# A change to a kernel

A Trainium2 kernel in raw Bass. Each change is traced through the code before it is run; then its result is given, and at the end why.

## The inputs

From the reference program:

~~~python
kernel_name = 'mk_conv_seq_d4_conv_nchw512_r2_6983b7'
~~~

The reference program's inputs, by name, type and shape:

~~~text
x: float32 [8, 256, 32, 32]
L0_conv_w_proj: float32 [256, 768]
L0_conv_b_proj: float32 [768]
L0_conv_w_out: float32 [256, 256]
L0_conv_b_out: float32 [256]
L1_conv_gn_w: float32 [256]
L1_conv_gn_b: float32 [256]
L1_conv_wq: float32 [256, 256]
L1_conv_bq: float32 [256]
L1_conv_wk: float32 [256, 256]
L1_conv_bk: float32 [256]
L1_conv_wv: float32 [256, 256]
L1_conv_bv: float32 [256]
L1_conv_wo: float32 [256, 256]
L1_conv_bo: float32 [256]
L2_conv_f_w: float32 [256, 256]
L2_conv_f_b: float32 [256]
L2_conv_g_w: float32 [256, 256]
L2_conv_g_b: float32 [256]
L2_conv_h_w: float32 [256, 256]
L2_conv_h_b: float32 [256]
L2_conv_o_w: float32 [256, 256]
L2_conv_o_b: float32 [256]
L3_conv_w_qk: float32 [256, 256]
L3_conv_b_qk: float32 [256]
L3_conv_w_v: float32 [256, 256]
L3_conv_b_v: float32 [256]
L3_conv_mix_weight: float32 [2, 32]
L3_conv_w_out: float32 [256, 256]
L3_conv_bn_weight: float32 [256]
L3_conv_bn_bias: float32 [256]
~~~

## The kernel

This version passes the check below. Parts that the changes do not touch are left out, as marked.

~~~python
from contextlib import ExitStack
import concourse.bass as bass
from concourse import mybir
F32 = mybir.dt.float32
F32R = mybir.dt.float32r
ALU = mybir.AluOpType
ACT = mybir.ActivationFunctionType
X = mybir.AxisListType.X
P = 128
B = 8
C = 256
N = 1024
CT = C // P
NT = N // P
HALF = N // 2
HEADS = 8
D = C // HEADS
G = P // D
NG = HEADS // G
IMAX = 96
NMAX = 2 * NT
K0 = IMAX + NMAX
HT = NT // 2
SEG = D // HT
UNITS = [(g, half) for g in range(NG) for half in range(2)]
SUMMED = 5
SUMMED_LAST = 6
DEPTH = 4
SLOTS = 3
WIN = 16
POOLED = 16
N2 = POOLED * POOLED
def summed(g, half):
    return SUMMED_LAST if (g, half) == UNITS[-1] else SUMMED
def adder(g, half, jt, pair):
    if jt == 0 or jt >= summed(g, half):
        return None
    return "vector" if (g, half) == UNITS[-1] else "pool"
def next_unit(g, half):
    k = UNITS.index((g, half)) + 1
    return UNITS[k] if k < len(UNITS) else None
def last_unit(g, half):
    k = UNITS.index((g, half))
    return UNITS[k - 1] if k else None
def score_tiles(g, half):
    return 2 if (g, half) == UNITS[-1] else G
def heads_of(g, half, k):
    n = G // score_tiles(g, half)
    return range(n * k, n * k + n)
def exp_of(g, half, jt, pair):
    return ("exp0", g, half, jt, score_tiles(g, half) // 2 * (pair + 1) - 1)
def key_tile(g, half, jt):
    if next_unit(g, half) and jt in (0, NT - 1):
        return ("s0", 0), ("s0", 1), ("st0", 0), ("st0", 1), ("st0", 2), ("st0", 3)
    if next_unit(g, half):
        return ("s0", 0), ("st0", 0), ("st0", 1), ("s0", 1), ("st0", 2), ("st0", 3)
    return ("st0", 0), ("st0", 1)
def rows_of(unit, k):
    g, half = unit
    h, t = divmod(k, HT)
    return g, h, HT * half + t
def tensor_steps():
    s = [("qk0", t, g) for g in range(NG) for t in range(2)]
    for k in range(G * HT):
        s += [("v0", k // 3 - 1)] if k in (3, 6, 9, 12) else []
        s += [("s0", *rows_of(UNITS[0], k))]
    s += [("m0", 0, 0)]
    for u in UNITS:
        for jt in range(NT):
            for kind, k in key_tile(*u, jt):
                s += [("st0", *u, jt, k)] if kind == "st0" else [("s0", *rows_of(next_unit(*u), 2 * jt + k))]
            s += [("pv0", *u, jt - 1)] if jt else []
            s += [("ex0", *last_unit(*u))] if last_unit(*u) and jt == 1 else []
            s += [("out0", 0)] if u == UNITS[-1] and jt == 4 else []
        s += [("pv0", *u, NT - 1), ("m0", *next_unit(*u)), ("den0", *u)] if next_unit(*u) else (
            [("den0", *u), ("pv0", *u, NT - 1)])
    s += [("ex0", *UNITS[-1]), ("out0", 1)]
    for layer in (1, 2):
        s += [("gn",), ("pv_groups",)] if layer == 1 else [("v", 2, 0)]
        s += [("qk", layer, t, ct) for t in range(2) for ct in range(CT)]
        s += [("v", 1, 0)] if layer == 1 else []
        s += [("s", layer, it) for it in range(NT)] + [("v", layer, 1)]
# ... lines 83 to 89 left out
    return s
def scalar_steps():
    s = [("qk0_hi", t, g) for g in range(NG) for t in range(2)]
    s += [("v0_kept", k) for k in range(4)]
    for u in UNITS:
        s += [("pv0_out", *last_unit(*u))] if last_unit(*u) else []
        s += [("max_cols", *u, t) for t in range(HT)]
        for jt in range(NT):
            s += [("exp0", *u, jt, k) for k in range(score_tiles(*u))]
            s += [("res_hi", *last_unit(*u))] if last_unit(*u) and jt == 2 else []
    s += [("pv0_out", *UNITS[-1]), ("res_hi", *UNITS[-1])]
    for layer in (1, 2):
        s += [("std", layer)] + [("norm_hi", layer, k, ct) for k in range(2) for ct in range(CT)]
        s += [("qk_hi", layer, t, ct) for t in range(2) for ct in range(CT)]
        s += [("v_hi", 1, 0)] if layer == 1 else []
        s += [("v_hi", layer, 1), ("exp_table", layer)]
        for n in range(NT - 1):
            s += [("exp_hi", layer, n), ("exp", layer, n)]
            s += [("pv_out", layer, 0)] if n == NT // 2 else []
# ... lines 109 to 112 left out
    s += [("smt_hi", 1), ("z_kept", 0), ("z_kept", 1)]
    return s
def vector_steps():
    s = [("qk0_lo", t, g) for g in range(NG) for t in range(2)]
    s += [("max0", *rows_of(UNITS[0], k)) for k in range(G * HT)]
    s += [(n, 0, 0) for n in ("neg_hi", "neg_copy", "neg_lo")] + [("max_rows", 0, 0, h) for h in range(G // 2)]
    for u in UNITS:
        last, following = last_unit(*u), next_unit(*u)
        for jt in range(NT):
            s += [("rec0", *last), ("rows0", *last)] if last and jt == 0 else []
            s += [("res", *last)] if last and jt == 2 else []
            s += [("x1", 0, ct) for ct in range(CT)] if u == UNITS[-1] and jt == 5 else []
            for pair in range(2):
                s += [("max0", *rows_of(following, 2 * jt + pair))] if following else []
                s += [("add0", *u, jt - 1, pair)] if jt and adder(*u, jt - 1, pair) == "vector" else []
        if following:
            s += [(n, *following) for n in ("neg_hi", "neg_copy", "neg_lo")]
            s += [("max_rows", *following, h) for h in range(G // 2)]
    s += [("stat", 1, 0, ct) for ct in range(CT)]
    s += [(n, *UNITS[-1]) for n in ("rec0", "rows0", "res", "res_lo")]
# ... lines 133 to 158 left out
    s += [("win_sum", 0), ("win_rec", 0), ("mt_in",), ("kbar",)]
    s += [("win_sum", 1), ("win_rec", 1), ("sm", 1)]
    s += [("mix", k) for k in range(4)] + [("mix_sum",), ("mix_rec",), ("mix_pi",)]
    s += [("smt_lo", 0), ("g_lo", 0), ("g_lo", 1), ("smt_lo", 1)]
    s += [("z_stat", ct, k) for ct in range(CT) for k in range(2)]
    return s
def pool_steps():
    s = []
    for u in UNITS:
        for jt in range(1, summed(*u)):
            s += [("add0", *u, jt, pair) for pair in range(2) if adder(*u, jt, pair) == "pool"]
            s += [("res_lo", *last_unit(*u))] if last_unit(*u) and jt == 2 else []
    s += [("pool", k, ct) for k in range(10) for ct in range(CT)] + [("sm", 0)]
    return s
class Steps:
    def __init__(self, names):
        assert len(set(names)) == len(names)
        self.names, self.count, self.place = names, len(names), {n: k + 1 for k, n in enumerate(names)}
    def at(self, b, *name):
        return (b + 1) * self.count + self.place[name]
    def before(self, b, *name):
        return b * self.count + self.place[name]
    def start(self):
        self.todo = list(self.names)
    def one(self, *name):
        assert self.todo.pop(0) == name, name
        return 1
def last_readers(name):
    kind, rest = name[0], name[1:]
# ... lines 188 to 200 left out
def conv_seq_kernel(nc, x, L0_w_proj, L0_b_proj, L0_w_out, L0_b_out, L1_gn_w, L1_gn_b, L1_wq, L1_bq,
# ... lines 202 to 204 left out
    tensor, scalar, vector, gps = (Steps(f()) for f in (tensor_steps, scalar_steps, vector_steps, pool_steps))
    tiles = [n for n in tensor.names if not n[0].startswith("pv")]
    place = {n: k for k, n in enumerate(tiles)}
    home, rings = {}, {"whole": 0, "rows": 0, "scores": 0}
    for n in tiles:
        kind, unit, looped = n[0], n[1:3], False
        if kind in ("st0", "den0"):
            looped = unit != UNITS[-1]
        elif kind == "s0":
            looped = n[3] // HT + n[1] > 0
        elif kind == "m0":
            looped = unit != UNITS[0]
        elif kind == "ex0":
            looped = next_unit(*unit) not in (None, UNITS[-1])
        ring = ("scores" if kind == "st0" else "rows") if looped else "whole"
        if ring == "scores":
            home[n] = ((2, 0), (2, 1), (3, 1 - n[2]))[rings[ring] % 3]
        else:
            home[n] = (rings[ring] % (2 if ring == "rows" else SLOTS), None)
        rings[ring] += 1
    def slot(*name):
        assert home[name][1] is None
        return home[name][0]
    def banks(name):
        k, half = home[name]
        return [(k, q) for q in range(2) if half in (None, q)]
# ... lines 231 to 245 left out
    z_dram = nc.dram_tensor("z_scratch", (B, P, CT, N), F32, kind="Internal").ap()
    w3f_dram = nc.dram_tensor("w3f_scratch", (P, CT, 2 * C), F32, kind="Internal").ap()
    wo3_dram = nc.dram_tensor("wo3_scratch", (P, CT, C), F32, kind="Internal").ap()
    x3_dram = nc.dram_tensor("x3_scratch", (B, P, CT, N), F32, kind="Internal").ap()
    with ExitStack() as ctx:
        def sb(name, shape, dt=F32):
            return ctx.enter_context(nc.sbuf_tensor(name, shape, dt))
        def sem(name):
            return ctx.enter_context(nc.semaphore(name))
        def share(*uses):
            made = {}
            for use in uses[:-1]:
                with ExitStack() as short:
                    for name, shape, dt in use:
                        made[name] = short.enter_context(nc.sbuf_tensor(name, shape, dt))
            for name, shape, dt in uses[-1]:
                made[name] = sb(name, shape, dt)
            return made
# ... lines 264 to 281 left out
        seg_own = sb("seg_own", [P, HT])
# ... lines 283 to 290 left out
        rec0 = sb("rec0", [P, P])
# ... lines 292 to 299 left out
        side, rows0, fin_side = shared["side"], shared["rows0"], shared["fin_side"]
# ... lines 301 to 321 left out
        FIN_ORDER = [B - 1, *range(B - 1)]
        tile = [ctx.enter_context(nc.psum_tensor(f"tile{k}", [P, N], F32)) for k in range(SLOTS)]
        pv = ctx.enter_context(nc.psum_tensor("pv", [P, N], F32))
        def where(*name):
            k, half = home[name]
            t = (*tile, pv)[k]
            return t[:] if half is None else t[:, half * HALF:(half + 1) * HALF]
        names = ["bq0", "bk0", "bv0", "bo0", "gnw", "gnb", "bq1", "bk1", "bv1", "bo1", "bq2", "bk2",
                 "bv2", "bo2", "b3", "bnw", "bnb", "bvo0", "bvo1", "bvo2", "scale", "shift", "bnscale", "bnshift"]
        def col(name, ct=None):
            k = 2 * names.index(name)
            return cols[:, k:k + 2] if ct is None else cols[:, k + ct:k + ct + 1]
# ... lines 334 to 347 left out
        vector_done = sem("vector_done"); pool_done = sem("pool_done")
# ... lines 349 to 355 left out
        NVEC = 3 * G + 14 + G + 2
        U = CT * C
# ... lines 358 to 385 left out
            def key_ones():
                sp.dma_start(stack[IMAX:K0, 1].rearrange("p g h (a n) -> p (g h a) n", n=P).bitcast(F32),
                             ones[0:NMAX, :].rearrange("p (a n) -> p a n", a=1)
                             .broadcast_to((NMAX, NG * G * N // P, P))).then_inc(key_ones_in, 16)
# ... lines 390 to 435 left out
        def _(pool):
            pe = nc.gpsimd
            made = 0
            def note(ins):
                nonlocal made
                made += 1
                ins.then_inc(consts_made, 1)
                pool.wait_ge(consts_made, made)
            note(pe.memset(ident[:], 0.0))
            note(pe.memset(ones[:], 1.0))
# ... lines 446 to 457 left out
                                      pattern=[[-w, P // w], [0, w]], channel_multiplier=1))
                note(pe.affine_select(out=v, in_=v, compare_op=ALU.is_ge, fill=0.0, base=w - 1,
                                      pattern=[[w, P // w], [0, w]], channel_multiplier=-1))
            note(pe.memset(segment[:], 0.0))
            note(pe.memset(segment[:, D - SEG:D], 1.0))
            pe.memset(win_r[:, 0:1], 1.0).then_inc(pool_done, gps.count)
            with pool.Fori(0, B) as b:
                gps.start()
                for u in UNITS:
                    for jt in range(1, summed(*u)):
                        for pair in range(2):
                            if adder(*u, jt, pair) != "pool":
                                continue
                            pool.wait_ge(scalar_done, scalar.at(b, *exp_of(*u, jt, pair)))
                            if u[0] == 1 and jt == 1:
                                pool.wait_ge(tensor_done, tensor.at(b, "den0", 0, u[1]))
                            if jt > 1:
                                if adder(*u, jt - 1, pair) == "pool":
                                    pool.wait_ge(pool_done, gps.at(b, "add0", *u, jt - 1, pair))
                                else:
                                    pool.wait_ge(vector_done, vector.at(b, "add0", *u, jt - 1, pair))
                            total = acc0[:, u[1], pair, :]
                            first = p0[:, 0, pair, :] if jt == 1 else total
                            pe.tensor_tensor(total, first, p0[:, jt % DEPTH, pair, :], ALU.add
                                             ).then_inc(pool_done, gps.one("add0", *u, jt, pair))
                        if jt == 2 and last_unit(*u):
                            g, half = last_unit(*u)
                            cols_ = slice(half * HALF, (half + 1) * HALF)
                            pool.wait_ge(scalar_done, scalar.at(b, "res_hi", g, half))
                            pe.tensor_tensor(side[:, 1, g, cols_], raw[:, cols_], side[:, 0, g, cols_].bitcast(F32),
                                             ALU.subtract).then_inc(pool_done, gps.one("res_lo", g, half))
                a5 = act[:].rearrange("p t (y c s) -> p t y c s", y=2 * POOLED, s=2)
                r5 = row_sum[:].rearrange("p t (y s) c -> p t y s c", s=2)
                x4 = xp[:].rearrange("p t (y c) -> p t y c", y=POOLED)
                for k in range(10):
                    half, part = divmod(k, 5)
                    if part == 0:
                        pool.wait_ge(vector_done, vector.at(b, "x", 2, half, 1))
                        y = slice(half * POOLED, (half + 1) * POOLED)
                        rows = slice(half * POOLED // 2, (half + 1) * POOLED // 2)
                        below = slice(max(rows.start, 1), rows.stop)
                        above = slice(below.start - 1, below.stop - 1)
                    if k:
                        pool.wait_ge(pool_done, gps.at(b, "pool", k - 1, CT - 1))
                    for ct in range(CT):
                        o, i0, i1, op = (
# ... lines 504 to 508 left out
                        )[part]
                        pe.tensor_tensor(o, i0, i1, op).then_inc(pool_done, gps.one("pool", k, ct))
                pool.wait_ge(vector_done, vector.at(b, "win_rec", 0))
                w4 = NT * C // WIN // 2
                w = kt[:, 0:NT // 2, :].rearrange("p t (w e) -> p (t w) e", e=WIN)
                pe.tensor_tensor(w, w, win_r[:, 0:w4].rearrange("p (w a) -> p w a", a=1).broadcast_to((P, w4, WIN)),
                                 ALU.mult).then_inc(pool_done, gps.one("sm", 0))
                assert not gps.todo
        @block.scalar
        def _(act_e):
            sc = nc.scalar
            ID = ACT.Identity
            def tile_wait(b, *name):
                act_e.wait_ge(tensor_done, tensor.at(b, *name))
                return where(*name)
# ... lines 524 to 557 left out
            with act_e.Fori(0, B) as b:
                scalar.start()
                def qk0_hi(t, g):
                    sc.activation(qk_r[:, t, 0, g, :], tile_wait(b, "qk0", t, g), ID, bias=col(("bq0", "bk0")[t], g)
                                  ).then_inc(scalar_done, scalar.one("qk0_hi", t, g))
# ... lines 563 to 569 left out
                def kept(u, jt, pair):
                    if jt >= summed(*u):
                        act_e.wait_ge(tensor_done, tensor.at(b, "den0", *u))
                    elif adder(*u, max(jt, 1), pair) == "pool":
                        act_e.wait_ge(pool_done, gps.at(b, "add0", *u, max(jt, 1), pair))
                    else:
                        act_e.wait_ge(vector_done, vector.at(b, "add0", *u, max(jt, 1), pair))
                def exp0(u, jt, k):
                    former = (u, jt - DEPTH) if jt >= DEPTH else (last_unit(*u), jt + NT - DEPTH)
                    heads = heads_of(*u, k)
                    pair = heads[0] // 2
                    if former[0] and heads[0] % 2 == 0:
                        act_e.wait_ge(tensor_done, tensor.at(b, "pv0", *former[0], former[1]))
                        kept(*former, pair)
                    first = heads[0] % 2 * HALF
                    sc.activation(p0[:, jt % DEPTH, pair, first:first + len(heads) * HALF], tile_wait(b, "st0", *u, jt, k),
                                  ACT.Exp, scale=float(D) ** -0.5).then_inc(scalar_done, scalar.one("exp0", *u, jt, k))
                def max_cols(g, half):
                    m = tile_wait(b, "m0", g, half)[0:NMAX, HALF:HALF + G // 2 * P].rearrange("p (h n) -> p h n", n=P)
                    for t in range(HT):
                        it = HT * half + t
                        sc.activation(stack[IMAX:K0, 0, g, G // 2:G, it * P:(it + 1) * P], m, ID, scale=mask8[:, it:it + 1]
                                      ).then_inc(scalar_done, scalar.one("max_cols", g, half, t))
                def pv0_out(g, half):
                    act_e.wait_ge(tensor_done, tensor.at(b, "pv0", g, half, NT - 1))
                    if g == 1:
                        act_e.wait_ge(pool_done, gps.at(b, "res_lo", 0, half))
                    s = slice(half * HALF, (half + 1) * HALF)
                    sc.activation(raw[:, s], pv[:, s], ID).then_inc(scalar_done, scalar.one("pv0_out", g, half))
                def res_hi(g, half):
                    act_e.wait_ge(vector_done, vector.at(b, "res", g, half))
                    s = slice(half * HALF, (half + 1) * HALF)
                    sc.activation(side[:, 0, g, s], raw[:, s], ID
                                  ).then_inc(scalar_done, scalar.one("res_hi", g, half))
                for s in stacked[0] + stacked[1]:
                    act_e.wait_ge(s, 48 * b + 48)
                for u in UNITS:
                    last = last_unit(*u)
                    if last:
                        pv0_out(*last)
                    max_cols(*u)
                    for jt in range(NT):
                        for k in range(score_tiles(*u)):
                            exp0(u, jt, k)
                        if last and jt == 2:
                            res_hi(*last)
                pv0_out(*UNITS[-1])
                res_hi(*UNITS[-1])
                for layer in (1, 2):
                    act_e.wait_ge(vector_done, vector.at(b, "var", layer))
                    sc.activation(y2, veps, ACT.Sqrt).then_inc(scalar_done, scalar.one("std", layer))
                    act_e.wait_ge(vector_done, vector.at(b, "shift", layer))
                    for k in range(2):
                        for ct in range(CT):
# ... lines 624 to 631 left out
                    def v_hi(l, k):
                        sc.activation(vh[:, 4 * k:4 * k + 4, :].rearrange("p t n -> p (t n)"),
                                      tile_wait(b, "v", l, k), ID).then_inc(scalar_done, scalar.one("v_hi", l, k))
                    def feat_hi(k):
                        dst = side[:, 0] if layer == 1 else xh
                        for ct in range(CT):
                            act_e.wait_ge(vector_done, vector.at(b, "x", layer, k, ct))
                            s = slice(k * HALF, (k + 1) * HALF)
                            sc.activation(dst[:, ct, s], act[:, ct, s], ID
                                          ).then_inc(scalar_done, scalar.one("feat_hi", layer + 1, k, ct))
# ... lines 642 to 645 left out
                    def pv_out(half):
                        act_e.wait_ge(tensor_done, tensor.at(b, "pv", layer, 4 * half + 3))
                        if half:
                            act_e.wait_ge(vector_done, vector.at(b, "x", layer, 0, 1))
                        sc.activation(raw[:], pv[:], ID).then_inc(scalar_done, scalar.one("pv_out", layer, half))
# ... lines 651 to 681 left out
                def smt_hi(ct):
                    sc.activation(qk_r[:, 0, 0, ct, :], tile_wait(b, "smt", ct), ID
                                  ).then_inc(scalar_done, scalar.one("smt_hi", ct))
# ... lines 685 to 706 left out
        def _(dve):
            ve = nc.vector
            TT, STT, TS = ve.tensor_tensor, ve.scalar_tensor_tensor, ve.tensor_scalar
# ... lines 710 to 718 left out
            for k, hi, lo in ((0, wqk[1, "q", "h"], wqk[1, "q", "l"]), (1, wqk[1, "k", "h"], wqk[1, "k", "l"]),
                              (3, wqk[2, "q", "h"], wqk[2, "q", "l"]), (4, wqk[2, "k", "h"], wqk[2, "k", "l"]),
                              (6, w3h, w3l)):
                dve.wait_ge(setup_scalar, 10 + k + (k == 6))
                TT(flat(lo), tile[k % SLOTS][:, 0:U], f(flat(hi)), ALU.subtract).then_inc(setup_vector, 1)
            for k in range(2):
                dve.wait_ge(setup_scalar, 20 + k)
# ... lines 726 to 732 left out
            for m in range(2):
                for dst, src in ((mix_own, m), (mix_other, 1 - m)):
                    v = lambda w: w[:].rearrange("p (h m e) -> p m h e", h=G, m=2)[:, m]
                    TS(v(dst), v(heads_mask), mixcol[:, src:src + 1], None, ALU.mult).then_inc(setup_vector, 1)
            TT(gn_rest[:], ident[:], gn_avg[:], ALU.subtract).then_inc(setup_vector, 1)
            first_rows = ident[:].rearrange("p (h t e) -> p h t e", h=G, e=SEG)[:, :, :, 0]
            TT(seg_own[:], first_rows[:, 0], first_rows[:, 1], ALU.add).then_inc(setup_vector, 1)
            for h in range(2, G):
                dve.wait_ge(setup_vector, 21 + h)
                TT(seg_own[:], seg_own[:], first_rows[:, h], ALU.add).then_inc(setup_vector, 1)
            TT(mask8[:], ident[0:NMAX, 0:NT], ident[0:NMAX, NT:NMAX], ALU.add).then_inc(setup_vector, 1)
            dve.wait_ge(setup_scalar, 22)
            TT(tmp[:, 0:C], b3row[:, 0:C], f(b3_parts[:]), ALU.subtract).then_inc(setup_vector, 1)
            TS(acc[:, 0:C], f(b3_parts[:]), ident[:, 0:1], None, ALU.mult).then_inc(setup_vector, 1)
            dve.wait_ge(setup_vector, 28)
            STT(b3_parts[:], tmp[:, 0:C], ident[:, D:D + 1], acc[:, 0:C], ALU.mult, ALU.add).then_inc(setup_vector, 1)
            for ct in range(CT):
                dve.wait_ge(setup_scalar, 23 + ct)
                TT(xl[:, ct, :], x_in[:, ct, :], f(xh[:, ct, :]), ALU.subtract).then_inc(setup_vector, 1)
            ve.memset(small[:], 0.0)
            ve.memset(pairs[:, 47:48], 1.0).then_inc(vector_done, vector.count)
            with dve.Fori(0, B) as b:
                vector.start()
                def own(*step):
                    dve.wait_ge(vector_done, vector.at(b, *step))
                def tile_wait(*name):
                    dve.wait_ge(tensor_done, tensor.at(b, *name))
                    return tile[slot(*name)]
                def scalar_wait(*step):
                    dve.wait_ge(scalar_done, scalar.at(b, *step))
                def qk0_lo(t, g):
                    scalar_wait("qk0_hi", t, g)
                    STT(qk_r[:, t, 1, g, :], tile[slot("qk0", t, g)][:], col(("bq0", "bk0")[t], g),
                        f(qk_r[:, t, 0, g, :]), ALU.add, ALU.subtract).then_inc(vector_done, vector.one("qk0_lo", t, g))
                def max0(g, h, it):
                    t = tile_wait("s0", g, h, it)
                    ve.tensor_reduce(maxima[:, h * NT + it:h * NT + it + 1], t[:], X, ALU.max
                                     ).then_inc(vector_done, vector.one("max0", g, h, it))
                def negate(key, heads, ts, last):
                    own(*last)
                    m3 = maxima[:, 0:heads * NT].rearrange("p (h t) -> p h t", h=heads)[:, :, ts]
                    hi = mh[:, 0:heads, ts]
                    TS(hi, m3, -1.0, None, ALU.mult).then_inc(vector_done, vector.one("neg_hi", *key))
                    own("neg_hi", *key)
                    ve.tensor_copy(negmax[:, 0:heads, 0, ts], f(hi)).then_inc(vector_done, vector.one("neg_copy", *key))
                    STT(negmax[:, 0:heads, 1, ts], m3, -1.0, f(hi), ALU.mult, ALU.subtract
                        ).then_inc(vector_done, vector.one("neg_lo", *key))
                def spread(dst, src, ts):
                    n = ts.stop - ts.start
                    return TT(dst.rearrange("p (t n) -> p t n", t=n),
                              src.rearrange("p (a n) -> p a n", a=1).broadcast_to((NMAX, n, P)),
                              mask8[:, ts].rearrange("p (t a) -> p t a", a=1).broadcast_to((NMAX, n, P)), ALU.mult)
                def add0(u, jt, pair):
                    scalar_wait(*exp_of(*u, jt, pair))
                    if u[0] == 1 and jt == 1:
                        dve.wait_ge(tensor_done, tensor.at(b, "den0", 0, u[1]))
                    if jt > 1:
                        if adder(*u, jt - 1, pair) == "vector":
                            own("add0", *u, jt - 1, pair)
                        else:
                            dve.wait_ge(pool_done, gps.at(b, "add0", *u, jt - 1, pair))
                    total = acc0[:, u[1], pair, :]
                    first = p0[:, 0, pair, :] if jt == 1 else total
                    TT(total, first, p0[:, jt % DEPTH, pair, :], ALU.add
                       ).then_inc(vector_done, vector.one("add0", *u, jt, pair))
                def max_rows(g, half):
                    ts = slice(half * HT, (half + 1) * HT)
                    negate((g, half), G, ts, ("max0", *rows_of((g, half), G * HT - 1)))
                    t = tile_wait("m0", g, half)
                    for h in range(G // 2):
                        spread(stack[IMAX:K0, 0, g, h, half * HALF:(half + 1) * HALF], t[0:NMAX, h * P:(h + 1) * P], ts
                               ).then_inc(vector_done, vector.one("max_rows", g, half, h))
                def inverse0(u):
                    den = tile_wait("den0", *u)
                    ve.reciprocal(rec0[:], den[:, 0:P]).then_inc(vector_done, vector.one("rec0", *u))
                    own("rec0", *u)
                    TT(rows0[:], rec0[:].rearrange("p (a n) -> p a n", a=1).broadcast_to((P, HT, P)),
                       seg_own[:].rearrange("p (t a) -> p t a", a=1).broadcast_to((P, HT, P)), ALU.mult
                       ).then_inc(vector_done, vector.one("rows0", *u))
                def normalise0(u):
                    scalar_wait("pv0_out", *u)
                    ex = tile_wait("ex0", *u)
                    s = slice(u[1] * HALF, (u[1] + 1) * HALF)
                    TT(raw[:, s], raw[:, s], ex[:, 0:HALF], ALU.mult).then_inc(vector_done, vector.one("res", *u))
                def res_lo(g, half):
                    scalar_wait("res_hi", g, half)
                    s = slice(half * HALF, (half + 1) * HALF)
                    TT(side[:, 1, g, s], raw[:, s], f(side[:, 0, g, s]), ALU.subtract
                       ).then_inc(vector_done, vector.one("res_lo", g, half))
                def x1(k):
                    if k == 0:
                        dve.wait_ge(act_loaded, 16 * b + 16)
                    t = tile_wait("out0", k)
                    for ct in range(CT):
                        a = act[:, ct, k * HALF:(k + 1) * HALF]
                        STT(a, t[:, ct * HALF:(ct + 1) * HALF], col("bvo0", ct), a, ALU.add, ALU.add
                            ).then_inc(vector_done, vector.one("x1", k, ct))
                def statistics(layer, k):
                    for ct in range(CT):
                        ve.bn_stats(stats[:, ct, k, :], act[:, ct, k * HALF:(k + 1) * HALF]
                                    ).then_inc(vector_done, vector.one("stat", layer, k, ct))
                def aggregate(layer):
                    own("stat", layer, 1, CT - 1)
                    ve.memset(pairs[:, 45:46], 0.0)
                    for ct in range(CT):
                        ve.bn_aggr(mv[:, ct, :], stats[:, ct]).then_inc(vector_done, vector.one("mv", layer, ct))
                for g in range(NG):
                    for t in range(2):
                        if g == 0 and t == 1:
                            dve.wait_ge(z_stored, 16 * b)
                            dve.wait_ge(x3_stored, 16 * b)
                            dve.wait_ge(pool_done, gps.before(b, "pool", 9, CT - 1))
                        qk0_lo(t, g)
                for k in range(G * HT):
                    max0(*rows_of(UNITS[0], k))
                max_rows(*UNITS[0])
                for u in UNITS:
                    last, following = last_unit(*u), next_unit(*u)
                    for jt in range(NT):
                        if last and jt == 0:
                            inverse0(last)
                        if last and jt == 2:
                            normalise0(last)
                        if not following and jt == 5:
                            x1(0)
                        for pair in range(2):
                            if following:
                                max0(*rows_of(following, 2 * jt + pair))
                            if jt and adder(*u, jt - 1, pair) == "vector":
                                add0(u, jt - 1, pair)
                    if following:
# ... lines 864 to 872 left out
                for layer in (1, 2):
                    aggregate(layer)
                    def v_lo(l, k):
                        scalar_wait("v_hi", l, k)
                        v = lambda w: w[:, 4 * k:4 * k + 4, :].rearrange("p t n -> p (t n)")
                        TT(v(vl), tile[slot("v", l, k)][:], f(v(vh)), ALU.subtract
                           ).then_inc(vector_done, vector.one("v_lo", l, k))
                    def feat_lo(l, k):
                        hi, lo = (side[:, 0], side[:, 1]) if l == 2 else (xh, xl)
                        for ct in range(CT):
                            scalar_wait("feat_hi", l, k, ct)
                            s = slice(k * HALF, (k + 1) * HALF)
                            TT(lo[:, ct, s], act[:, ct, s], f(hi[:, ct, s]), ALU.subtract
                               ).then_inc(vector_done, vector.one("feat_lo", l, k, ct))
                    own("mv", layer, 1)
                    if layer == 1:
                        t = tile_wait("gn")
                        ve.tensor_copy(gdev, t[:, 2:4]).then_inc(vector_done, vector.one("gn_dev"))
                        own("gn_dev")
                        TT(gsq, gdev, gdev, ALU.mult).then_inc(vector_done, vector.one("gn"))
                        dve.wait_ge(tensor_done, tensor.at(b, "pv_groups"))
                        TS(veps, t[:, 4:6], 1e-6, None, ALU.add).then_inc(vector_done, vector.one("var", 1))
# ... lines 895 to 950 left out
                    def reciprocal(half):
                        den = tile_wait("den", layer, half)
                        ve.reciprocal(den[:, 0:HALF], den[:, 0:HALF]).then_inc(vector_done, vector.one("rec", layer, half))
                    def finish(half):
                        own("rec", layer, half)
                        scalar_wait("pv_out", layer, half)
                        r3 = raw[:].rearrange("p (t n) -> p t n", t=CT)
                        TT(r3, r3, tile[slot("den", layer, half)][:, 0:HALF].rearrange("p (a n) -> p a n", a=1).broadcast_to((P, CT, HALF)),
                           ALU.mult).then_inc(vector_done, vector.one("out", layer, half))
                        own("out", layer, half)
                        for ct in range(CT):
                            a = act[:, ct, half * HALF:(half + 1) * HALF]
                            STT(a, r3[:, ct, :], col(f"bvo{layer}", ct), a, ALU.add, ALU.add
                                ).then_inc(vector_done, vector.one("x", layer, half, ct))
                    def exp_lo(n):
                        scalar_wait("exp" if n < NT - 1 else "exp_hi", layer, n)
                        TT(pl[:, n % 2, :], p12[:, n % 2, :], f(ph[:, n % 2, :]), ALU.subtract
                           ).then_inc(vector_done, vector.one("exp_lo", layer, n))
                    def add(n):
                        if n % 4 > 1:
                            own("add", layer, n - 1)
                        elif n == 5:
                            dve.wait_ge(tensor_done, tensor.at(b, "den", layer, 0))
                        first = p12[:, 0, :] if n % 4 == 1 else acc[:]
                        scalar_wait("exp", layer, n)
                        TT(acc[:], first, p12[:, n % 2, :], ALU.add).then_inc(vector_done, vector.one("add", layer, n))
# ... lines 977 to 1001 left out
                def wide(ap):
                    return ap.rearrange("p (w a) -> p w a", a=1).broadcast_to((P, W4, WIN))
# ... lines 1004 to 1021 left out
                def windows(k):
                    w, ws = kw[:, k * W4:(k + 1) * W4, :], win[:, k * W4:(k + 1) * W4]
                    wr = win_r[:, k * W4:(k + 1) * W4]
                    scalar_wait("kt_exp", k)
                    ve.tensor_reduce(ws, w, X, ALU.add).then_inc(vector_done, vector.one("win_sum", k))
                    own("win_sum", k)
                    ve.reciprocal(wr, ws).then_inc(vector_done, vector.one("win_rec", k))
                    if k == 1:
                        own("win_rec", k)
                        TT(w, w, wide(wr), ALU.mult).then_inc(vector_done, vector.one("sm", k))
# ... lines 1032 to 1053 left out
                def smt_lo(ct):
                    scalar_wait("smt_hi", ct)
                    TT(qk_r[:, 0, 1, ct, :], tile[slot("smt", ct)][:], f(qk_r[:, 0, 0, ct, :]), ALU.subtract
                       ).then_inc(vector_done, vector.one("smt_lo", ct))
# ... lines 1058 to 1070 left out
            def link(ins):
                nonlocal chain
                chain += 1
                ins.then_inc(bn_steps, 1)
                dve.wait_ge(bn_steps, chain)
# ... lines 1076 to 1094 left out
        def _(pe):
            mm = nc.tensor.matmul
            halves = [slice(0, HALF), slice(HALF, N)]
            def three(out, lhs, rhs, first=True, last=True, low=None):
                n = len(lhs[0])
                for m, (a, c) in enumerate(((0, 0), (1, 0), (0, 1))):
                    if c and low:
                        low()
                    for kt_ in range(n):
                        ins = mm(out, lhs[a][kt_], rhs[c][kt_], start=first and kt_ == 0 and m == 0,
                                 stop=last and kt_ == n - 1 and m == 2)
                return ins
# ... lines 1107 to 1146 left out
            with pe.Fori(0, B) as b:
                tensor.start()
                def scalar_wait(*step):
                    pe.wait_ge(scalar_done, scalar.at(b, *step))
                def vector_wait(*step):
                    pe.wait_ge(vector_done, vector.at(b, *step))
                def free(*name, but=None):
                    for engine, count in leavers(b, *name):
                        if engine == but:
                            continue
                        pe.wait_ge(scalar_done if engine == "scalar" else vector_done, count)
                    return where(*name)
                kts = range(CT)
                def qk0(t, g):
                    o = free("qk0", t, g)
                    for s in halves:
                        ins = three(o[:, s], [[w[:, kt_, t, g * P:(g + 1) * P] for kt_ in kts] for w in (w0h, w0l)],
                                    [[v[:, kt_, s] for kt_ in kts] for v in (xh, xl)])
                    ins.then_inc(tensor_done, tensor.one("qk0", t, g))
                def s0(g, h, it):
                    if it == 0 or it == HT:
                        pe.wait_ge(stacked[g][h], 48 * b + 48)
                    o = free("s0", g, h, it)
                    for s in halves:
                        ins = mm(o[:, s], stack[0:IMAX, 0, g, h, it * P:(it + 1) * P], stack[0:IMAX, 1, g, h, s],
                                 start=True, stop=True)
                    ins.then_inc(tensor_done, tensor.one("s0", g, h, it))
                def m0(g, half):
                    vector_wait("neg_lo", g, half)
                    o = free("m0", g, half)
                    for h in range(G):
                        i = h // 2 * HALF + h % 2 * P
                        ins = nc.tensor.transpose(o[0:NMAX, i:i + P],
                                                  negmax[:, h].rearrange("p s t -> p (s t)"), ident[:])
                    ins.then_inc(tensor_done, tensor.one("m0", g, half))
                def st0(g, half, jt, k):
                    if g == 0 and half == 0 and jt == 0 and k == 0:
                        pe.wait_ge(key_ones_in, 16 * b + 16)
                    if home["st0", g, half, jt, k][0] == SLOTS and jt == 0 and last_unit(g, half):
                        scalar_wait("pv0_out", *last_unit(g, half))
                    heads = heads_of(g, half, k)
                    if jt == 0 and G // 2 in heads:
                        scalar_wait("max_cols", g, half, HT - 1)
                    o = free("st0", g, half, jt, k, but="scalar" if jt == 0 and G // 2 in heads and last_unit(g, half) else None)
                    for q, h in enumerate(heads):
                        if jt == 0 and h < G // 2:
                            vector_wait("max_rows", g, half, h)
                        ins = mm(o[:, halves[q]], stack[0:K0, 1, g, h, jt * P:(jt + 1) * P],
                                 stack[0:K0, 0, g, h, halves[half]], start=True, stop=True)
                    ins.then_inc(tensor_done, tensor.one("st0", g, half, jt, k))
                def pv0(g, half, jt):
                    scalar_wait(*exp_of(g, half, jt, 1))
                    if jt == 0 and g == 1:
                        scalar_wait("pv0_out", 0, half)
                    for h in range(G):
                        ins = mm(pv[D * h:D * h + D, halves[half]], v0[:, jt, g * P + D * h:g * P + D * h + D],
                                 p0[:, jt % DEPTH, h // 2, halves[h % 2]], start=jt == 0, stop=jt == NT - 1)
                    ins.then_inc(tensor_done, tensor.one("pv0", g, half, jt))
                def den0(g, half):
                    o, top = free("den0", g, half), summed(g, half)
                    for jt in (*range(top, NT), top - 1):
# ... lines 1208 to 1211 left out
                        elif (g, half) == UNITS[-1]:
                            for pair in range(2):
                                vector_wait("add0", g, half, jt, pair)
                        else:
                            for pair in range(2):
                                pe.wait_ge(pool_done, gps.at(b, "add0", g, half, jt, pair))
                        src = acc0[:, half] if jt < top else p0[:, jt % DEPTH]
                        for t in range(HT):
                            seg = segment[:, D - SEG - SEG * t:2 * D - SEG - SEG * t]
                            for h in range(G):
                                i = (h % 2) * HALF + t * P
                                ins = mm(o[D * h:D * h + D, 0:P], seg, src[:, h // 2, i:i + P],
                                         start=t == 0 and jt == top, stop=t == HT - 1 and jt == top - 1)
                    ins.then_inc(tensor_done, tensor.one("den0", g, half))
                def ex0(g, half):
                    o = free("ex0", g, half)
                    vector_wait("rows0", g, half)
                    mm(o[:, 0:HALF], heads_mask[:], rows0[:], start=True, stop=True
                       ).then_inc(tensor_done, tensor.one("ex0", g, half))
                def out0(k):
                    o = free("out0", k)
                    for g, part_w, part in ((0, 0, 0), (0, 1, 0), (0, 0, 1), (1, 0, 0), (1, 1, 0), (1, 0, 1)):
                        if (g, part_w) == (1, 0):
                            if part == 0:
                                scalar_wait("res_hi", 1, k)
                            else:
                                if k == 0:
                                    pe.wait_ge(pool_done, gps.at(b, "res_lo", 1, 0))
                                else:
                                    vector_wait("res_lo", 1, k)
                        for ct in range(CT):
                            ins = mm(o[:, halves[ct]], (wo0h, wo0l)[part_w][:, g, ct * P:(ct + 1) * P],
                                     side[:, part, g, halves[k]], start=(g, part_w, part) == (0, 0, 0),
                                     stop=(g, part) == (1, 1))
                    ins.then_inc(tensor_done, tensor.one("out0", k))
# ... lines 1247 to 1251 left out
                def v0_tile(k):
                    o = free("v0", k)
                    for q in range(2):
                        i = slice((2 * k + q) * P, (2 * k + q + 1) * P)
                        ins = three(o[:, q * C:(q + 1) * C], [[v[:, kt_, i] for kt_ in kts] for v in (xh, xl)],
                                    [[w[:, kt_, 2, :] for kt_ in kts] for w in (w0h, w0l)])
                    ins.then_inc(tensor_done, tensor.one("v0", k))
# ... lines 1259 to 1263 left out
                for u in UNITS:
                    last, following = last_unit(*u), next_unit(*u)
                    for jt in range(NT):
                        for kind, k in key_tile(*u, jt):
                            if kind == "st0":
                                st0(*u, jt, k)
                            else:
                                s0(*rows_of(following, 2 * jt + k))
                        if jt:
                            pv0(*u, jt - 1)
                        if last and jt == 1:
                            ex0(*last)
                        if not following and jt == 4:
                            out0(0)
                    if following:
                        pv0(*u, NT - 1)
                        m0(*following)
                        den0(*u)
                    else:
                        den0(*u)
# ... lines 1284 to 1286 left out
                for layer in (1, 2):
                    if layer == 1:
                        vector_wait("mv", 1, 1)
                        o = free("gn")
                        mm(o[:, 0:2], gn_avg[:], mv[:, :, 0], start=True, stop=True)
                        mm(o[:, 2:4], gn_rest[:], mv[:, :, 0], start=True, stop=True)
                        mm(o[:, 4:6], gn_avg[:], mv[:, :, 1], start=True, stop=False
                           ).then_inc(tensor_done, tensor.one("gn"))
                        vector_wait("gn")
                        mm(o[:, 4:6], gn_avg[:], gsq, start=False, stop=True
                           ).then_inc(tensor_done, tensor.one("pv_groups"))
                    def v_tile(k):
                        if layer == 2 and k == 1:
                            vector_wait("feat_lo", 2, 1, CT - 1)
                        feat = (xh, xl) if layer == 1 else (side[:, 0], side[:, 1])
                        wh, wl = wqk[layer, "v", "h"], wqk[layer, "v", "l"]
                        o = free("v", layer, k)
                        for q in range(4):
                            j = slice((4 * k + q) * P, (4 * k + q + 1) * P)
                            ins = three(o[:, q * C:(q + 1) * C], [[v[:, kt_, j] for kt_ in kts] for v in feat],
                                        [[w[:, kt_, :] for kt_ in kts] for w in (wh, wl)])
                        ins.then_inc(tensor_done, tensor.one("v", layer, k))
                    if layer == 2:
                        vector_wait("feat_lo", 2, 0, CT - 1)
                        v_tile(0)
                    for t in range(2):
# ... lines 1313 to 1333 left out
                    def negated():
                        vector_wait("neg_lo", layer)
                        nc.tensor.transpose(free("m", layer)[0:NMAX, 0:P], negmax[:, 0].rearrange("p s t -> p (s t)"),
                                            ident[:]).then_inc(tensor_done, tensor.one("m", layer))
                    def scores(n):
                        half, jp = divmod(n, 4)
                        o = free("st", layer, n)
                        for q in range(2):
                            j = slice((2 * jp + q) * P, (2 * jp + q + 1) * P)
                            three(o[:, halves[q]], [[qk_r[:, 1, part, kt_, j] for kt_ in kts] for part in range(2)],
                                  [[qk_r[:, 0, part, kt_, halves[half]] for kt_ in kts] for part in range(2)], last=False)
                    def less_maxima(n):
                        for q in range(2):
                            ins = mm(tile[slot("st", layer, n)][:, halves[q]], ones_r[:], max_in[:, halves[n // 4]],
                                     start=False, stop=True)
                        ins.then_inc(tensor_done, tensor.one("st", layer, n))
# ... lines 1350 to 1364 left out
                    def sums(half):
                        if half == 0:
                            vector_wait("fold", layer)
                        else:
                            vector_wait("add", layer, NT - 1)
                        o = free("den", layer, half)
                        for q in range(half + 1):
                            ins = mm(o[:, 0:HALF], ones[:], acc[:, halves[q]], start=q == 0, stop=q == half)
                        ins.then_inc(tensor_done, tensor.one("den", layer, half))
# ... lines 1374 to 1448 left out
_INS = ["x", "L0_conv_w_proj", "L0_conv_b_proj", "L0_conv_w_out", "L0_conv_b_out", "L1_conv_gn_w", "L1_conv_gn_b",
# ... lines 1450 to 1453 left out
def kernel(**inputs):
# ... lines 1455 to 1460 left out
    for name in _INS:
        a = _np.ascontiguousarray(inputs[name])
        arrays[f"in_{name}_dram"] = a
        args.append(nc.dram_tensor(f"in_{name}_dram", a.shape, _mybir.dt.from_np(a.dtype), kind="ExternalInput").ap())
    args.append(nc.dram_tensor("out_dram", (B, C, 32, 32), F32, kind="ExternalOutput").ap())
# ... lines 1466 to 1469 left out
~~~

## The check

Each version is built for the chip and then run in the instruction-level simulator with its race detector on. The run must end, and the outputs must be finite and agree with the reference within bounds. A version can fail by a data race, a semaphore race, a deadlock, NaN or inf, wrong values, a read of memory that it has not written, or a refusal by the build. The simulator fills memory that was never written with NaN and refuses most reads of bytes that still belong to an earlier tile.

## Change 1, to the kernel above

~~~diff
--- before.py
+++ after.py
@@ -70,7 +70,7 @@
             for kind, k in key_tile(*u, jt):
                 s += [("st0", *u, jt, k)] if kind == "st0" else [("s0", *rows_of(next_unit(*u), 2 * jt + k))]
             s += [("pv0", *u, jt - 1)] if jt else []
-            s += [("ex0", *last_unit(*u))] if last_unit(*u) and jt == 1 else []
+            s += [("ex0", *last_unit(*u))] if last_unit(*u) and jt == 2 else []
             s += [("out0", 0)] if u == UNITS[-1] and jt == 4 else []
         s += [("pv0", *u, NT - 1), ("m0", *next_unit(*u)), ("den0", *u)] if next_unit(*u) else (
             [("den0", *u), ("pv0", *u, NT - 1)])
@@ -96,7 +96,7 @@
         s += [("max_cols", *u, t) for t in range(HT)]
         for jt in range(NT):
             s += [("exp0", *u, jt, k) for k in range(score_tiles(*u))]
-            s += [("res_hi", *last_unit(*u))] if last_unit(*u) and jt == 2 else []
+            s += [("res_hi", *last_unit(*u))] if last_unit(*u) and jt == 3 else []
     s += [("pv0_out", *UNITS[-1]), ("res_hi", *UNITS[-1])]
     for layer in (1, 2):
         s += [("std", layer)] + [("norm_hi", layer, k, ct) for k in range(2) for ct in range(CT)]
@@ -119,8 +119,8 @@
     for u in UNITS:
         last, following = last_unit(*u), next_unit(*u)
         for jt in range(NT):
-            s += [("rec0", *last), ("rows0", *last)] if last and jt == 0 else []
-            s += [("res", *last)] if last and jt == 2 else []
+            s += [("rec0", *last), ("rows0", *last)] if last and jt == 1 else []
+            s += [("res", *last)] if last and jt == 3 else []
             s += [("x1", 0, ct) for ct in range(CT)] if u == UNITS[-1] and jt == 5 else []
             for pair in range(2):
                 s += [("max0", *rows_of(following, 2 * jt + pair))] if following else []
@@ -167,7 +167,7 @@
     for u in UNITS:
         for jt in range(1, summed(*u)):
             s += [("add0", *u, jt, pair) for pair in range(2) if adder(*u, jt, pair) == "pool"]
-            s += [("res_lo", *last_unit(*u))] if last_unit(*u) and jt == 2 else []
+            s += [("res_lo", *last_unit(*u))] if last_unit(*u) and jt == 3 else []
     s += [("pool", k, ct) for k in range(10) for ct in range(CT)] + [("sm", 0)]
     return s
 class Steps:
@@ -480,7 +480,7 @@
                             first = p0[:, 0, pair, :] if jt == 1 else total
                             pe.tensor_tensor(total, first, p0[:, jt % DEPTH, pair, :], ALU.add
                                              ).then_inc(pool_done, gps.one("add0", *u, jt, pair))
-                        if jt == 2 and last_unit(*u):
+                        if jt == 3 and last_unit(*u):
                             g, half = last_unit(*u)
                             cols_ = slice(half * HALF, (half + 1) * HALF)
                             pool.wait_ge(scalar_done, scalar.at(b, "res_hi", g, half))
@@ -611,7 +611,7 @@
                     for jt in range(NT):
                         for k in range(score_tiles(*u)):
                             exp0(u, jt, k)
-                        if last and jt == 2:
+                        if last and jt == 3:
                             res_hi(*last)
                 pv0_out(*UNITS[-1])
                 res_hi(*UNITS[-1])
@@ -849,9 +849,9 @@
                 for u in UNITS:
                     last, following = last_unit(*u), next_unit(*u)
                     for jt in range(NT):
-                        if last and jt == 0:
+                        if last and jt == 1:
                             inverse0(last)
-                        if last and jt == 2:
+                        if last and jt == 3:
                             normalise0(last)
                         if not following and jt == 5:
                             x1(0)
@@ -1271,7 +1271,7 @@
                                 s0(*rows_of(following, 2 * jt + k))
                         if jt:
                             pv0(*u, jt - 1)
-                        if last and jt == 1:
+                        if last and jt == 2:
                             ex0(*last)
                         if not following and jt == 4:
                             out0(0)
~~~

### Trace

1. Hunks in the diff's order.
- `tensor_steps`: `("ex0", *last_unit(*u))` goes from jt 1 to jt 2. It touches `place`, the ring numbering in `home`, and the `tensor_done` counts.
- `scalar_steps`: `res_hi` goes from jt 2 to jt 3 (`scalar_done` counts; `side`, `raw`).
- `vector_steps`: `rec0`, `rows0` go from jt 0 to jt 1, and `res` from jt 2 to jt 3 (`vector_done`; `rec0`, `rows0`, `raw`, the den0 and ex0 PSUM tiles).
- `pool_steps`: `res_lo` goes from jt 2 to jt 3 (`pool_done`; `side`).
- Pool body, scalar body, vector body (`inverse0`, `normalise0`), tensor body (`ex0`): the same moves in the emitting code.

2. Agreement between lists and bodies. `Steps.one` asserts `self.todo.pop(0) == name`.
- Tensor emits key tiles, `pv0(jt-1)`, then `ex0` at jt 2, then `out0`; the list has that order.
- Vector emits `inverse0` at 1, `normalise0` at 3, `x1` at 5, then the pair loop; the list agrees.
- Scalar emits all `exp0` of jt 3, then `res_hi`; the list agrees.
- Pool runs jt in `range(1, summed(*u))`, which is 1..4 or 1..5. So jt 3 exists in every unit, and `res_lo` comes after the add0 entries in both.
The printed parts give no assertion failure.

3. Ring numbering. C = 256 and P = 128 give NG = 2; D = 32, G = 4, NT = 8, HT = 4. The units are (0,0), (0,1), (1,0), (1,1). The rows ring is `rings[ring] % 2`, so its tiles alternate over tile0 and tile1.
- `den0` is in rows for the first three units (`looped = unit != UNITS[-1]`).
- `m0` is in rows unless the unit is (0,0).
- `s0` is in rows when `n[3] // HT + n[1] > 0`, which holds for rows of (0,1), (1,0) and (1,1).
- `ex0` is in rows for (0,0) and (0,1).
`home` follows the new order, because it is computed from `tensor.names`.

4. Question: den0's tile is now read one jt later, so who wants its slot in the meantime? Take the border from unit (0,0) to (0,1).
- Unit (0,0) ends with `[("pv0", *u, NT - 1), ("m0", *next_unit(*u)), ("den0", *u)]`.
- Call the rows slot of `m0(0,1)` r. Then `den0(0,0)` has 1-r.
- Unit (0,1) has a following unit (1,0). At jt 0, `key_tile` returns `("s0", 0), ("s0", 1), ("st0", 0), ...`, with both s0 first. They are `rows_of((1,0), 0)` and `rows_of((1,0), 1)`, that is s0(1,0,0) and s0(1,0,1), both in rows since g = 1.
- The rows ring gets nothing else between: `st0` goes to the scores ring, and pv steps are not in `tiles`.
- So s0(1,0,0) takes slot r, after m0's readers. s0(1,0,1) takes slot 1-r, the whole tile that `den0(0,0)` wrote in its columns 0:P.

5. What s0(1,0,1) must wait for. `s0` begins with `o = free("s0", g, h, it)`, which waits `pe.wait_ge(scalar_done if engine == "scalar" else vector_done, count)` for the leavers of the slot. The bodies of `leavers` and `last_readers` are left out. The printed reader of den0's tile is `inverse0`: `den = tile_wait("den0", *u)`, then `ve.reciprocal(rec0[:], den[:, 0:P]).then_inc(vector_done, vector.one("rec0", *u))`. A free of that slot that protects the data waits for `vector_done` at the place of `rec0` (0,0). That place is computed from the changed list, so it is now later.

6. Vector's order in unit (0,1), by hand.
- Before: jt 0 held rec0, rows0, then max0 of rows 0 and 1.
- After: jt 0 holds max0(1,0,0), max0(1,0,1); jt 1 holds rec0(0,0), rows0(0,0), max0(1,0,2), max0(1,0,3).
- `max0` starts with `t = tile_wait("s0", g, h, it)`, that is `dve.wait_ge(tensor_done, tensor.at(b, "s0", 1, 0, 1))` for the second.
- VectorE's queue is strict FIFO by the Trainium skill's TensorE page, and the wait stands in its one instruction stream. So rec0 is not issued until s0(1,0,1) has incremented `tensor_done`.

7. Closing the circle. On TensorE, s0(1,0,1) waits for `vector_done` to reach rec0(0,0). On VectorE, rec0(0,0) sits behind max0(1,0,1), which waits for s0(1,0,1). Neither count can come from elsewhere: `vector_done` is moved in the loop by vector steps in order, and `tensor_done` by tensor steps in order. The TensorE queue's reordering pulls only LDWEIGHTS ahead, and a semaphore wait on the sequencer is not passed. This is a cycle in trip b = 0.

8. Does another order rescue it? Is s0(1,0,1) possibly on a slot other than den0's? With two slots and consecutive ring numbers m0 = n, den0 = n+1, s0 = n+2, s0 = n+3, the parity of n+3 equals that of n+1 whatever n is. Moving ex0 alters n in later units, not these differences. The old code had rec0 ahead of both max0 steps, so its free was met. The moved ex0 cannot break the cycle, since it comes at jt 2.

9. The other borders. Into (1,0) from (0,1) the same four rows tiles appear: m0(1,0), den0(0,1), s0(1,1 rows) twice, and the same circle would arise. Into (1,1) there is no following unit, so no s0 or max0 stands in front of rec0(1,0) there.

10. Remaining places.
- `res` at jt 3 waits `pv0_out` and `ex0` (jt 2), both earlier on their engines.
- Scalar's `res_hi` at jt 3 waits `res`; Pool's `res_lo` waits `res_hi`. exp0 of jt 4 needs `add0` of jt 1 through `kept`, which precedes Pool's `res_lo`.
- `out0(0)` at jt 4 of (1,1) waits `res_hi(1,0)` and `res_lo(1,0)`, both of jt 3.
- `raw` and `side` keep their waits: `pv0_out` with g 1 waits `res_lo` of group 0.
- The single `rows0` is rewritten only after `res` of the unit before, which waited for its ex0.
No second fault shows.

11. Weighing. The one unseen link is the content of `leavers`. If it did not cover rec0, s0 would overwrite den0's tile before it is read; but the passing kernel recycles two slots by it, and `free` is the only release printed in `s0`. The circle of steps 5 to 7 lies on every schedule, in the first batch, before any output of the loop is complete. The forecast is that TensorE and VectorE wait on each other for ever in unit (0,1) at jt 0.

Verdict before the run: it deadlocks (chance of passing: 4 in 100).

### Result

The version deadlocked.

~~~text
DeadlockException: Deadlock detected!
simulate(): machine quiescent with 12 timeline(s) still parked — deadlock:
  Core 0: PE waits for DVE, DVE waits for PE.
  The program has branches, so an instruction said to be still to come may never run.
  Core 0: PE is stuck at I-3734 (Matmult, kernel.py:1171): vector_done (Sem120) is 331 and must be >= 333. DVE I-1820 (TensorScalarPtr, kernel.py:765) adds 1 on each pass of its loop, and DVE is stuck in that loop at I-2009; 283 more instructions would add to it.
  Core 0: DVE is stuck at I-2009 (TensorReduce, kernel.py:769): tensor_done (Sem118) is 391 and must be >= 392. PE I-3165 (Matmult, kernel.py:1104) adds 1 on each pass of its loop, and PE is stuck in that loop at I-3734; 306 more instructions would add to it.
  Core 0: SP is stuck at I-153 (DMACopy, kernel.py:403): tensor_done (Sem118) is 391 and must be >= 535. PE I-3165 (Matmult, kernel.py:1104) adds 1 on each pass of its loop, and PE is stuck in that loop a
~~~

## Trying a fix

Steps 4 to 7 found it. PE waits in s0(1,0,1) for vector_done 333, 284 + 49, rec0(0,0)'s place; DVE stands at 331, in max0(1,0,1), wanting tensor_done 392, 307 + 85, that s0. Restoring rec0 and rows0 to jt 0 mends every border; the other deferrals stay.

~~~diff
--- before.py
+++ after.py
@@ -120,5 +120,5 @@
         last, following = last_unit(*u), next_unit(*u)
         for jt in range(NT):
-            s += [("rec0", *last), ("rows0", *last)] if last and jt == 1 else []
+            s += [("rec0", *last), ("rows0", *last)] if last and jt == 0 else []
             s += [("res", *last)] if last and jt == 3 else []
             s += [("x1", 0, ct) for ct in range(CT)] if u == UNITS[-1] and jt == 5 else []
@@ -850,5 +850,5 @@
                     last, following = last_unit(*u), next_unit(*u)
                     for jt in range(NT):
-                        if last and jt == 1:
+                        if last and jt == 0:
                             inverse0(last)
                         if last and jt == 3:
~~~

rec0(0,0) takes place 47, ahead of both max0 steps, so den0's slot is released first. The later ex0 shifts ring slots: the second s0 of jt 3 now needs ex0's slot, but res precedes both max0 steps there. In unit (1,1) the first st0 of jt 4 needs it, after res at jt 3. Counts and space are unchanged. The remaining risk is a left-out line that assumes the older ring positions. Chance of passing: 91 in 100.

The patched version passed the check.

The pass bears out the cause and shows no second fault that the order hid; the patched version was not run on a chip. The patch cures the fault. It gives up the deferral of `rec0` and `rows0`. The later `ex0`, `res`, `res_hi` and `res_lo` stay. Another place to mend is `inverse0`, split so that only `rec0` returns to jt 0; that was not run.

## Why change 1 failed

The rule comes from the code and the message: the reader that frees a ring slot must not queue behind a wait on the tile that reuses it. Before the change, `inverse0` at jt 0 stood ahead of both `max0` steps. A chip would hang too: the waits are real semaphores, and the Trainium skill's page on debugging hangs lists unsatisfiable waits among the usual causes.

The trace in hindsight. Steps 4 to 7 decided it, and the ring order, the unit border and b = 0 hold. One remark is false, without effect on the verdict: step 8 says that moving `ex0` alters n in later units. In units (0,1) and (1,0) only `ex0` and the two `s0` tiles of jt 2 that it used to precede change their ring numbers, so n at the later borders is as before.

Step 5 rested on the left-out `leavers`; the message settles that doubt, since PE's wait is for exactly the place of `rec0(0,0)`, and it excludes the overwrite of step 11. Step 9's circle at the next border was not reached by the failing run. Step 10 named no second fault, and the passing run of the patched version, which keeps the other moves, showed none.

To carry over. When a read that frees a ring slot is moved later in an engine's in-order stream, find the tile that next takes that slot and check that the engine does not first wait for that tile, or for anything that comes only after it.
